# A change to a kernel

A Trainium2 kernel in raw Bass. Each change is traced through the code before it is run; then its result is given, and at the end why.

## The inputs

The reference program's inputs, by name, type and shape:

~~~text
x: float32 [4096, 128]
adj: float32 [4096, 4096]
L0_gnn_W_l: float32 [128, 128]
L0_gnn_W_r: float32 [128, 128]
L0_gnn_W_h: float32 [128, 128]
L0_gnn_W_g: float32 [128, 128]
L0_gnn_gamma: float32 [1]
L1_gnn_d_list: float32 [3, 4096]
L1_gnn_weight: float32 [128, 128]
L1_gnn_filt: float32 [3, 4096]
L1_gnn_bias: float32 [128]
~~~

## The kernel

This version passes the check below. Parts that the changes do not touch are left out, as marked.

~~~python
import concourse.bass as bass
from concourse import mybir
from contextlib import ExitStack
def preln_attention_graph_kernel(nc, x, adj, w_l, w_r, w_h, w_g, gamma, d_list, weight, filt, bias, out):
    f32, f32r = mybir.dt.float32, mybir.dt.float32r
    ALU, ACT, AX = mybir.AluOpType, mybir.ActivationFunctionType, mybir.AxisListType
    N, D = x.shape
    P = 128
    SQ = 32
    NQ = P // SQ
    TILES = N // P
    HALF = N // 2
    SEG = HALF // NQ
    HT = TILES // 2
    EPS = 1e-5
    ROWS = 512
    BLOCKS = ROWS // SQ
    CT = ROWS // P
    GC = HALF // ROWS
    UT = 2
    UNITS = HT // UT
    UE = UT * ROWS
    LU = 4
    LOADS = UNITS // LU
    NT, NH, NL = 4, 8, 4
    LOAD_INC = 16 * NQ
    POOL_E = 704
    RT = 4
    RG = HT // RT
    GROUPS = ((0, (0, 1), False),
              (1, (1, 0), True),
              (1, (1,), False),
              (0, (0, 1), True),
              (1, (1, 0), False),
              (0, (0,), False))
    FIRST_VISIT = [GC * sum(len(x[1]) for x in GROUPS[:g]) for g in range(len(GROUPS))]
    QR = 256
    QCH = N // QR
    QT = QR // P
    SG = 1024
    SUNITS = QT * (N // SG)
    PK = 2
    PUNITS = TILES // PK
    NPT = 4
    ctx = ExitStack()
    with ctx:
        def sb(name, shape, dt=f32):
            return ctx.enter_context(nc.sbuf_tensor(name, shape, dt))
        def sem(name):
            return ctx.enter_context(nc.semaphore(name))
        stat_hi = sb("stat_hi", [P, TILES, D], f32r)
        stat_lo = sb("stat_lo", [P, TILES, D], f32r)
# ... lines 53 to 55 left out
        raw = sb("raw", [P, 2 * QT * N])
# ... lines 57 to 62 left out
        xw_hi = keyT_hi.rearrange("p (t d) -> p t d", d=D)
        xw_lo = keyT_lo.rearrange("p (t d) -> p t d", d=D)
        adj_hi = [split[:, i * UE:(i + 1) * UE] for i in range(NH)]
        adj_lo = [split[:, (NH + i) * UE:(NH + i + 1) * UE] for i in range(NL)]
        LE = LU * UE
        adj_in = [raw[:, 0:LE], raw[:, 2 * LE:3 * LE]]
        turned = [raw[:, LE + i * UE:LE + (i + 1) * UE] for i in range(NT)]
        xwT = raw[:, 3 * LE:3 * LE + HALF]
        yT = raw[:, 3 * LE + HALF:3 * LE + 2 * HALF]
# ... lines 72 to 83 left out
        bias_sb = sb("bias_sb", [P, CT, D])
# ... lines 85 to 90 left out
        nmax = sb("nmax", [P, 2, QT])
        rsum = sb("rsum", [P, 2, QT])
        coef = sb("coef", [P, 2, QT])
        uT = sb("uT", [P, ROWS])
        bt_half, btT = uT[:, 0:QR], uT[:, QR:2 * QR]
        hn = sb("hn", [P, CT, D])
        zrow = hn
        h2T = sb("h2T", [P, ROWS])
        outb = sb("outb", [P, CT, D])
        bank = [ctx.enter_context(nc.psum_tensor(f"bank{i}", [P, 2 * 512], f32)) for i in range(4)]
        sco_ps = [bank[0], bank[1]]
        pT_ps = [bank[2][:, 0:512], bank[2][:, 512:1024], bank[3][:, 512:1024]]
        pv_ps = bank[3][:, 0:512]
        q_ps = bank[3][:, 512:512 + QR]
        one = [bank[i // 2][:, 512 * (i % 2):512 * (i % 2) + 512] for i in range(8)]
        acc_ps, dual_ps = bank[0], bank[1]
        row_ps, h2_ps, xw_ps = one[4], one[5], one[6]
        st_ps = [one[7], one[6]]
        x_in = sem("x_in"); resid_in = sem("resid_in"); w_in = sem("w_in")
        ident_set = sem("ident_set"); ident_ok = sem("ident_ok")
        dve_step = sem("dve_step")
        stats_ok = sem("stats_ok"); norm_ok = sem("norm_ok"); srow_ok = sem("srow_ok"); products_ok = sem("products_ok")
        key_hi_ok = sem("key_hi_ok")
        pe_setup = sem("pe_setup")
        var_ok = sem("var_ok"); std_ok = sem("std_ok")
        h_ok = sem("h_ok"); hT_ps = sem("hT_ps"); keyT_done = sem("keyT_done"); stat_done = sem("stat_done")
        q_raw = sem("q_raw"); q_split = sem("q_split"); qh_ok = sem("qh_ok")
        sco_raw = sem("sco_raw"); sco_out = sem("sco_out"); max_ok = sem("max_ok"); exp_ok = sem("exp_ok")
        pT_raw = sem("pT_raw"); pT_hi_ok = sem("pT_hi_ok"); pT_ok = sem("pT_ok"); pv_unit = sem("pv_unit")
        bt_half_ok = sem("bt_half_ok"); bt_ok = sem("bt_ok"); att_raw = sem("att_raw"); att_ok = sem("att_ok")
        adj_loaded = [sem(f"adj_loaded{i}") for i in range(LOADS)]
        adj_turned = sem("adj_turned"); hi_ok = sem("hi_ok"); lo_dve = sem("lo_dve"); lo_pool = sem("lo_pool")
        unit_done = sem("unit_done")
        acc_out = sem("acc_out"); dual_out = sem("dual_out"); rows_raw = sem("rows_raw"); rows_ok = sem("rows_ok")
        var2_ok = sem("var2_ok"); std2_ok = sem("std2_ok"); hn_ok = sem("hn_ok")
        h2_raw = sem("h2_raw"); h2T_ok = sem("h2T_ok"); xw_raw = sem("xw_raw"); xw_out = sem("xw_out")
        y_ok = sem("y_ok"); part_raw = sem("part_raw"); part_ok = sem("part_ok")
        st_raw = sem("st_raw"); z_ok = sem("z_ok"); st_hi = sem("st_hi"); st_lo = sem("st_lo")
        out_ready = sem("out_ready"); stored = sem("stored")
        from_one = {"scalar": (acc_out, dual_out, h2T_ok, xw_out), "vector": (rows_ok, y_ok, part_ok, out_ready),
                    "tensor": (rows_raw, h2_raw, part_raw, xw_raw), "sync": (stored,)}
        def start_counts(eng, name):
            for s in from_one[name]:
                eng.sem_inc(s, 1)
        def wait(eng, s, value):
            if isinstance(value, int) and value <= 0:
                return
            eng.wait_ge(s, value + 1 if any(s is x for xs_ in from_one.values() for x in xs_) else value)
        def passes(eng, chunk, flush):
            last = None
            for g in range(len(GROUPS)):
                chunk(g, 0, last)
                with eng.Fori(1, GC) as k:
                    chunk(g, k, (g, k - 1))
                last = (g, GC - 1)
            flush(last)
        def visit_number(g, k, j):
            return FIRST_VISIT[g] + len(GROUPS[g][1]) * k + j
        def ahead(before, plan, u):
            for pos, step in plan:
                if pos == u:
                    step()
        def at(c, size):
            return slice(c, c + size) if isinstance(c, int) else bass.ds(c, size)
        def stacked(t2d, b):
            return t2d[:, P * b:P * (b + 1)]
        def key_columns(kT, g):
            v = kT.rearrange("p (h q b s) -> p h b q s", h=2, q=NQ, s=SQ)
            return v[:, g // (HT // 4), 4 * (g % (HT // 4)):4 * (g % (HT // 4)) + 4]
        def stacked_rows(yh, q):
            return yh.rearrange("p (b q s) -> p q b s", q=NQ, s=SQ)[:, at(q, 1)].rearrange("p q b s -> p (q b) s")
        def tile_of(t3d, t):
            return t3d[:, t, :] if isinstance(t, int) else t3d[:, bass.ds(t, 1), :].rearrange("p a d -> p (a d)")
        W_LOADS = 5 + 1 + CT + 2 * 2 * NQ
        block = ctx.enter_context(nc.Block())
        @block.sync
        def _(sp):
            start_counts(sp, "sync")
            xq = x.rearrange("(h q b s) d -> h q s b d", h=2, q=NQ, s=SQ)
            for h in range(2):
                for q in range(NQ):
                    sp.dma_start(xs[SQ * q:SQ * (q + 1), HT * h:HT * (h + 1), :], xq[h, q]).then_inc(x_in, 16)
            for t, w in ((wl_sb, w_l), (wr_sb, w_r), (wh_sb, w_h), (wg_sb, w_g), (w1_sb[:, :], weight)):
                sp.dma_start(t, w[:, :]).then_inc(w_in, 16)
            sp.dma_start(gamma_sb[:, :], gamma[None, :].to_broadcast([P, 1])).then_inc(w_in, 16)
            for t in range(CT):
                sp.dma_start(bias_sb[:, t, :], bias[None, :].to_broadcast([P, D])).then_inc(w_in, 16)
            for t, w in ((dl, d_list), (fl, filt)):
                for h in range(2):
                    for q in range(NQ):
                        sp.dma_start(t[HT * h:HT * (h + 1), :, SQ * q:SQ * (q + 1)],
                                     w.rearrange("j (h q b s) -> h q b j s", h=2, q=NQ, s=SQ)[h, q]).then_inc(w_in, 16)
            sp.dma_start(resid[:, :, :], x.rearrange("(t p) d -> p t d", p=P)).then_inc(resid_in, 16)
            av = adj.rearrange("(c a r) (h q l w) -> q h c l r a w", a=BLOCKS, r=SQ, h=2, q=NQ, l=LOADS)
            ov = out.rearrange("(c t p) d -> c p t d", t=CT, p=P)
            def load(g, k, j, l, rows):
                cols = GROUPS[g][1]
                v = visit_number(g, k, j)
                if isinstance(v, int) and v == 0:
                    sp.wait_ge(pT_raw, PUNITS * (QCH - 1 + l))
                else:
                    wait(sp, adj_turned, UNITS * v + LU * l - (LOADS - 1) * LU)
                dst = adj_in[l].rearrange("p (a w) -> p a w", a=BLOCKS)
                for q in reversed(range(NQ)):
                    src = av[q, cols[j], at(rows, 1), l]
                    sp.dma_start(dst[SQ * q:SQ * (q + 1)], src.rearrange("c r a w -> (c r) a w"))\
                      .then_inc(adj_loaded[l], 16)
            def store(g, k):
                n = GC * (g - 4) + k
                wait(sp, out_ready, n + 1)
                sp.dma_start(ov[at(GC * GROUPS[g][0] + k, 1)].rearrange("c p t d -> (c p) t d"), outb[:, :, :])\
                  .then_inc(stored, 16)
            def chunk(g, k, after):
                rows = GC * GROUPS[g][0] + k
                if not isinstance(k, int):
                    rows = sp.snap(rows)
                for j in range(len(GROUPS[g][1])):
                    for l in range(LOADS):
                        load(g, k, j, l, rows)
                if after and after[0] >= 4:
                    store(*after)
            passes(sp, chunk, lambda after: store(*after))
            wait(sp, stored, 16 * 2 * GC)
        @block.gpsimd
        def _(pool):
            nc.gpsimd.memset(eps_sb[:, :], EPS).then_inc(ident_ok, 1)
            nc.gpsimd.memset(ident[:, :], 0.0).then_inc(ident_set, 1)
            pool.wait_ge(ident_set, 1)
            nc.gpsimd.affine_select(out=ident[:, :], in_=ident[:, :], compare_op=ALU.not_equal, fill=1.0,
                                    base=0, pattern=[[-1, P]], channel_multiplier=1).then_inc(ident_ok, 1)
            def chunk(g, k, after):
                for j in range(len(GROUPS[g][1])):
                    for u in range(UNITS):
                        n = UNITS * visit_number(g, k, j) + u
                        wait(pool, hi_ok, n + 1)
                        wait(pool, unit_done, n - NL + 1)
                        nc.gpsimd.tensor_tensor(adj_lo[u % NL][:, 0:POOL_E], turned[u % NT][:, 0:POOL_E],
                                                adj_hi[u % NH][:, 0:POOL_E].bitcast(f32), ALU.subtract)\
                          .then_inc(lo_pool, 1)
            passes(pool, chunk, lambda after: None)
        @block.vector
        def _(dve):
            start_counts(dve, "vector")
            count = [0]
            def link(ins):
                count[0] = count[0] + 1
                ins.then_inc(dve_step, 1)
                dve.wait_ge(dve_step, count[0])
            def mean_and_var(t0, t1):
                m = [mom[:, i, t0:t1] for i in range(6)]
                s = stats[:, t0:t1, :]
                link(nc.vector.tensor_tensor(m[0], s[:, :, 1], s[:, :, 4], ALU.add))
                link(nc.vector.tensor_tensor(m[1], s[:, :, 1], s[:, :, 4], ALU.subtract))
                link(nc.vector.tensor_tensor(m[3], s[:, :, 2], s[:, :, 5], ALU.add))
                link(nc.vector.tensor_scalar(m[2], m[0], 0.5, None, ALU.mult))
                link(nc.vector.scalar_tensor_tensor(m[4], m[1], 0.25, m[1], ALU.mult, ALU.mult))
                return nc.vector.scalar_tensor_tensor(m[5], m[3], 1.0 / D, m[4], ALU.mult, ALU.add)
            dve.wait_ge(x_in, 16 * 2 * NQ)
            with dve.Fori(0, TILES - 3, 4) as t0:
                for t in range(4):
                    nc.vector.bn_stats(tile_of(stats, t0 + t), tile_of(xs, t0 + t)).then_inc(stats_ok, 1)
            dve.wait_ge(stats_ok, TILES)
            mean_and_var(0, TILES).then_inc(var_ok, 1)
            dve.wait_ge(std_ok, 1)
            link(nc.vector.reciprocal(mom[:, 1, :], mom[:, 0, :]))
            with dve.Fori(0, TILES - 3, 4) as t0:
                for t in range(4):
                    nc.vector.tensor_scalar(tile_of(xs, t0 + t), tile_of(xs, t0 + t), mom[:, 2, at(t0 + t, 1)],
                                            mom[:, 1, at(t0 + t, 1)], ALU.subtract, ALU.mult).then_inc(norm_ok, 1)
            dve.wait_ge(norm_ok, TILES)
            G = TILES // 4
            for g in range(4):
                h = xs[:, G * g:G * (g + 1), :]
                nc.vector.tensor_scalar(h, h, 0.0, None, ALU.max).then_inc(h_ok, 1)
            for g in range(4):
                dve.wait_ge(stat_done, g + 1)
# ... lines 267 to 272 left out
            link(nc.vector.tensor_tensor(srow, fl[:, 0, :], fl[:, 1, :], ALU.add))
            nc.vector.tensor_tensor(srow, srow, fl[:, 2, :], ALU.add).then_inc(srow_ok, 1)
            dve.wait_ge(pe_setup, 1)
            nc.vector.tensor_copy(wT[:, :, :], one[0][:, 0:3 * D].rearrange("p (a d) -> p a d", a=3))\
# ... lines 277 to 282 left out
            for g in range(TILES // 4):
# ... lines 284 to 286 left out
                ps = one[2 + g % 2].rearrange("p (b q s) -> p b q s", b=4, q=NQ)
                nc.vector.tensor_tensor(lo, ps, hi.bitcast(f32), ALU.subtract).then_inc(keyT_done, 1)
            dve.wait_ge(resid_in, 16)
            def q_part(c):
                wait(dve, qh_ok, c + 1)
                nc.vector.tensor_tensor(q_lo, q_ps, q_hi.bitcast(f32), ALU.subtract).then_inc(q_split, 1)
            def score_part(c, h):
                wait(dve, pT_raw, PUNITS * (c - 1))
                for u in range(SUNITS):
                    wait(dve, sco_raw, SUNITS * c + u + 1)
# ... lines 297 to 306 left out
            def prob_part(c):
                for u in range(PUNITS):
                    n = PUNITS * c + u
                    wait(dve, pT_hi_ok, n + 1)
                    s = probT[:, u % NPT]
                    nc.vector.tensor_tensor(s[:, :, 1, :], pT_ps[u % 3].rearrange("p (k r) -> p k r", k=PK),
                                            s[:, :, 0, :].bitcast(f32), ALU.subtract).then_inc(pT_ok, 1)
                wait(dve, bt_half_ok, c + 1)
                nc.vector.tensor_tensor(btT, pv_ps[:, 0:QR], bt_half, ALU.add).then_inc(bt_ok, 1)
            def att_part(c, h, base):
                wait(dve, exp_ok, c + 1)
                count[0] = base
                link(nc.vector.reciprocal(coef[:, h, :], rsum[:, h, :]))
                link(nc.vector.tensor_scalar(coef[:, h, :], coef[:, h, :], gamma_sb[:, 0:1], None, ALU.mult))
                wait(dve, att_raw, c + 1)
                for t in range(QT):
                    r = tile_of(resid, QT * c + t)
                    last = nc.vector.scalar_tensor_tensor(r, pv_ps[:, D * t:D * (t + 1)], coef[:, h, t:t + 1], r,
                                                          ALU.mult, ALU.add)
                last.then_inc(att_ok, 1)
# ... lines 327 to 333 left out
            def step(c, h):
                score_part(c + 1, 1 - h)
                att_part(c - 1, 1 - h, base0 + 2 * (c - 1))
                q_part(c + 2)
                prob_part(c)
# ... lines 339 to 346 left out
            att_part(c + 1, 0, base0 + 2 * (c + 1))
            prob_part(c + 2)
            att_part(c + 2, 1, base0 + 2 * (c + 2))
            dve.wait_ge(att_ok, QCH)
            def turn(v, u):
                n = UNITS * v + u
                l = u // LU
                if u % LU == 0:
                    wait(dve, adj_loaded[l], LOAD_INC * (v + 1))
                wait(dve, hi_ok, n - NT + 1)
                wait(dve, lo_pool, n - NT + 1)
                src = adj_in[l].rearrange("p (a b s) -> p b a s", a=BLOCKS, s=SQ)[:, UT * (u % LU):UT * (u % LU) + UT]
                dst = turned[u % NT].rearrange("p (b a s) -> p b a s", b=UT, s=SQ)
                nc.vector.transpose(dst, src).then_inc(adj_turned, 1)
            def low(v, u):
                n = UNITS * v + u
                wait(dve, hi_ok, n + 1)
                wait(dve, unit_done, n - NL + 1)
                nc.vector.tensor_tensor(adj_lo[u % NL][:, POOL_E:], turned[u % NT][:, POOL_E:],
                                        adj_hi[u % NH][:, POOL_E:].bitcast(f32), ALU.subtract).then_inc(lo_dve, 1)
            LN_LINKS = 1 + 5 + 1
            base_rows = count[0]
            def rows_first(c):
                count[0] = base_rows + LN_LINKS * c
                wait(dve, rows_raw, c + 1)
                r = resid[:, at(CT * c, CT), :]
                wait(dve, h2_raw, c)
                nc.vector.tensor_tensor(hn[:, :, :], row_ps.rearrange("p (t d) -> p t d", t=CT), r, ALU.add)\
                  .then_inc(rows_ok, 1)
                wait(dve, rows_ok, c + 1)
                for t in range(CT):
                    nc.vector.bn_stats(stats[:, t, :], hn[:, t, :])
                link(nc.vector.tensor_tensor(r, hn[:, :, :], bias_sb[:, :, :], ALU.add))
                mean_and_var(0, CT).then_inc(var2_ok, 1)
            def rows_second(c):
                count[0] = base_rows + LN_LINKS * c + 6
                wait(dve, std2_ok, c + 1)
                link(nc.vector.reciprocal(mom[:, 1, 0:CT], mom[:, 0, 0:CT]))
                for t in range(CT):
                    last = nc.vector.tensor_scalar(hn[:, t, :], hn[:, t, :], mom[:, 2, t:t + 1], mom[:, 1, t:t + 1],
                                                   ALU.subtract, ALU.mult)
                last.then_inc(hn_ok, 1)
            def add_y(k):
                wait(dve, acc_out, 2 * GC + k + 1)
                y = stacked_rows(yT, k)
                nc.vector.tensor_tensor(y, uT[:, :].rearrange("p (b s) -> p b s", s=SQ), y, ALU.add).then_inc(y_ok, 1)
            def add_part(k):
                wait(dve, part_raw, k + 1)
                r = resid[:, at(CT * k, CT), :]
                nc.vector.tensor_tensor(r, h2_ps.rearrange("p (t d) -> p t d", t=CT), r, ALU.add).then_inc(part_ok, 1)
            def rows_out(g, k):
                n = GC * (g - 4) + k
                wait(dve, rows_raw, 2 * GC + n + 1)
                wait(dve, stored, 16 * n)
                nc.vector.tensor_tensor(outb[:, :, :], row_ps.rearrange("p (t d) -> p t d", t=CT),
                                        resid[:, at(CT * (GC * GROUPS[g][0] + k), CT), :], ALU.add).then_inc(out_ready, 1)
            def restack(g, i):
                m = RG * g + i
                ps = st_ps[i % 2].rearrange("p (t d) -> p t d", t=RT)
                t0 = HT * GROUPS[g][0] + RT * i
                if g < 2:
                    dve.wait_ge(st_hi, m + 1)
                    nc.vector.tensor_tensor(xw_lo[:, t0:t0 + RT, :], ps, xw_hi[:, t0:t0 + RT, :].bitcast(f32),
                                            ALU.subtract).then_inc(st_lo, 1)
                else:
                    dve.wait_ge(st_raw, m + 1)
                    dve.wait_ge(st_lo, m)
                    for t in range(RT):
                        last = nc.vector.tensor_scalar(zrow[:, t, :], ps[:, t, :], scale[:, t0 + t:t0 + t + 1], None,
                                                       ALU.mult)
                    last.then_inc(z_ok, 1)
                    dve.wait_ge(st_hi, m + 1)
                    nc.vector.tensor_tensor(stat_lo[:, t0:t0 + RT, :], zrow[:, :, :],
                                            stat_hi[:, t0:t0 + RT, :].bitcast(f32), ALU.subtract).then_inc(st_lo, 1)
            def plan_of(after, g):
                if not after:
                    return []
                a, k = after
                first, second = {1: (4, 5), 2: (3, 3)}.get(g, (6, 8)) if a < g else (6, 8)
                plan = []
                if a < 2:
                    c = GC * a + k
                    plan = [(first, lambda: rows_first(c)), (second, lambda: rows_second(c))]
                elif a == 2:
                    plan = [(4, lambda: add_y(k))]
                elif a == 3:
                    plan = [(7, lambda: add_part(k))]
                else:
                    plan = [(6, lambda: rows_out(a, k))]
                if a < g and a < 4:
                    start, by = {0: (8, 1), 1: (3, 0), 2: (5, 1), 3: (6, 1)}[a]
                    plan += [(start + by * i, lambda i=i: restack(a, i)) for i in range(RG)]
                return plan
            turn(0, 0)
            def chunk(g, k, after):
                plan = plan_of(after, g)
                for j in range(len(GROUPS[g][1])):
                    v = visit_number(g, k, j)
                    for u in range(UNITS):
                        ahead(after, plan, UNITS * j + u)
                        if u < UNITS - 1:
                            turn(v, u + 1)
                        elif not (g == len(GROUPS) - 1 and isinstance(k, int) and k == GC - 1):
                            turn(v + 1, 0)
                        low(v, u)
            def flush(after):
                rows_out(*after)
            last = None
            for g in range(len(GROUPS)):
                chunk(g, 0, last)
                end = GC if g < len(GROUPS) - 1 else GC - 1
                with dve.Fori(1, end) as k:
                    chunk(g, k, (g, k - 1))
                if end < GC:
                    chunk(g, GC - 1, (g, GC - 2))
                last = (g, GC - 1)
            flush(last)
        @block.scalar
        def _(act):
# ... lines 466 to 469 left out
            G = TILES // 4
            for g in range(4):
                act.wait_ge(h_ok, g + 1)
                nc.scalar.activation(stat_hi[:, G * g:G * (g + 1), :], xs[:, G * g:G * (g + 1), :],
                                     ACT.Copy).then_inc(stat_done, 1)
            for g in range(TILES // 4):
                act.wait_ge(hT_ps, g + 1)
                hi = key_columns(keyT_hi, g)
                ps = one[2 + g % 2].rearrange("p (b q s) -> p b q s", b=4, q=NQ)
                nc.scalar.activation(hi, ps, ACT.Copy).then_inc(key_hi_ok, 1)
            def q_part(c):
                wait(act, q_raw, c + 1)
                wait(act, sco_raw, SUNITS * c)
                nc.scalar.activation(q_hi, q_ps, ACT.Copy).then_inc(qh_ok, 1)
            def exp_part(c, h):
                wait(act, max_ok, c + 1)
                for t in range(QT):
                    last = nc.scalar.activation(scores[:, h, t, :], scores[:, h, t, :], ACT.Exp,
                                                bias=nmax[:, h, t:t + 1], scale=-1.0, accum_out=rsum[:, h, t:t + 1])
                last.then_inc(exp_ok, 1)
            def prob_part(c):
                for u in range(PUNITS):
                    n = PUNITS * c + u
                    wait(act, pT_raw, n + 1)
                    wait(act, pv_unit, n - NPT + 1)
                    nc.scalar.activation(probT[:, u % NPT][:, :, 0, :],
                                         pT_ps[u % 3].rearrange("p (k r) -> p k r", k=PK), ACT.Copy)\
                      .then_inc(pT_hi_ok, 1)
                wait(act, pv_unit, PUNITS * (c + 1))
                nc.scalar.activation(bt_half, pv_ps[:, QR:2 * QR], ACT.Copy).then_inc(bt_half_ok, 1)
            q_part(0)
            q_part(1)
            exp_part(0, 0)
            def step(c, h):
                q_part(c + 2)
                prob_part(c)
                exp_part(c + 1, 1 - h)
# ... lines 507 to 513 left out
            prob_part(QCH - 1)
            def take(g, k):
                o = GC * g + k
                wait(act, unit_done, UNITS * (visit_number(g, k, len(GROUPS[g][1]) - 1) + 1))
                src = acc_ps[:, at(512 * (k % 2), 512)]
                if g == 3:
                    wait(act, st_raw, RG * 3)
                    nc.scalar.activation(stacked_rows(yT, k), src.rearrange("p (b s) -> p b s", s=SQ), ACT.Copy)\
                      .then_inc(acc_out, 1)
                    return
                if g < 2:
                    wait(act, rows_raw, o)
                elif g == 2:
                    wait(act, rows_raw, 2 * GC)
                    wait(act, y_ok, k)
                else:
                    wait(act, y_ok, GC)
                    wait(act, rows_raw, 2 * GC + GC * (g - 4) + k)
                nc.scalar.activation(uT[:, :], src, ACT.Copy).then_inc(acc_out, 1)
            def take_dual(g, k):
                src = dual_ps[:, at(512 * (k % 2), 512)]
                if g == 1:
                    dst, src = stacked_rows(yT, k), src.rearrange("p (b s) -> p b s", s=SQ)
                else:
                    dst = h2T[:, :]
                    wait(act, xw_raw, 2 * GC)
                    wait(act, part_raw, k)
                wait(act, unit_done, UNITS * (visit_number(g, k, len(GROUPS[g][1]) - 1) + 1))
                nc.scalar.activation(dst, src, ACT.Copy).then_inc(dual_out, 1)
            def std2(c):
                wait(act, var2_ok, c + 1)
                nc.scalar.activation(mom[:, 0, 0:CT], mom[:, 5, 0:CT], ACT.Sqrt, bias=eps_sb[:, 0:1]).then_inc(std2_ok, 1)
            def relu_out(c):
                wait(act, h2_raw, c + 1)
                wait(act, xw_raw, c)
                nc.scalar.activation(h2T[:, :], h2_ps, ACT.Relu).then_inc(h2T_ok, 1)
            def take_xw(g, k):
                wait(act, xw_raw, GC * g + k + 1)
                if g == 1:
                    wait(act, st_raw, RG)
                nc.scalar.activation(stacked_rows(xwT, k), xw_ps.rearrange("p (b s) -> p b s", s=SQ), ACT.Copy)\
                  .then_inc(xw_out, 1)
            def restack(g, i):
                m = RG * g + i
                t0 = HT * GROUPS[g][0] + RT * i
                if g < 2:
                    act.wait_ge(st_raw, m + 1)
                    nc.scalar.activation(xw_hi[:, t0:t0 + RT, :], st_ps[i % 2].rearrange("p (t d) -> p t d", t=RT),
                                         ACT.Copy).then_inc(st_hi, 1)
                else:
                    act.wait_ge(z_ok, m - 2 * RG + 1)
                    nc.scalar.activation(stat_hi[:, t0:t0 + RT, :], zrow[:, :, :], ACT.Copy).then_inc(st_hi, 1)
            def plan_of(after, g):
                if not after:
                    return []
                a, k = after
                c = GC * a + k
                if a < 2:
                    at_take, at_std, at_relu, at_xw = ({1: (2, 4, 6, 7), 2: (3, 3, 3, 3)}.get(g) if a < g
                                                       else (3, 7, 11, 13))
                    plan = [(at_take, lambda: take(a, k))]
                    if a == 1:
                        plan += [(at_take, lambda: take_dual(a, k))]
                    plan += [(at_std, lambda: std2(c)), (at_relu, lambda: relu_out(c)), (at_xw, lambda: take_xw(a, k))]
                elif a == 2:
                    plan = [(3, lambda: take(a, k))]
                elif a == 3:
                    plan = [(3, lambda: take(a, k)), (3, lambda: take_dual(a, k))]
                else:
                    plan = [(3, lambda: take(a, k))]
                if a < g and a < 4:
                    start, by = {0: (8, 1), 1: (3, 0), 2: (6, 1), 3: (7, 1)}[a]
                    plan += [(start + by * i, lambda i=i: restack(a, i)) for i in range(RG)]
                return plan
            def chunk(g, k, after):
                plan = plan_of(after, g)
                for j in range(len(GROUPS[g][1])):
                    for u in range(UNITS):
                        ahead(after, plan, UNITS * j + u)
                        n = UNITS * visit_number(g, k, j) + u
                        wait(act, adj_turned, n + 1)
                        wait(act, unit_done, n - NH + 1)
                        nc.scalar.activation(adj_hi[u % NH], turned[u % NT], ACT.Copy).then_inc(hi_ok, 1)
            passes(act, chunk, lambda after: take(*after))
        @block.tensor
        def _(pe):
            start_counts(pe, "tensor")
            mm, tr = nc.tensor.matmul, nc.tensor.transpose
            pe.wait_ge(ident_ok, 2)
            pe.wait_ge(w_in, 16 * W_LOADS)
            for i, w in enumerate((wl_sb, wr_sb, wh_sb)):
                last = tr(one[0][:, D * i:D * (i + 1)], w, ident[:, :])
            last.then_inc(pe_setup, 1)
            for g in range(TILES // 4):
                pe.wait_ge(h_ok, g // 2 + 1)
                wait(pe, keyT_done, g - 1)
                for b in range(4):
                    last = tr(one[2 + g % 2][:, P * b:P * (b + 1)], xs[:, 4 * g + b, :], ident[:, :])
# ... lines 612 to 618 left out
            def queries(c):
                wait(pe, q_split, c)
                wait(pe, pT_ok, PUNITS * (c - 2))
                k_hi, k_lo = keyT_hi[:, at(QR * c, QR)], keyT_lo[:, at(QR * c, QR)]
                mm(q_ps, g_hi[:, :], k_hi, start=True, stop=False)
                mm(q_ps, g_hi[:, :], k_lo, start=False, stop=False)
                mm(q_ps, g_lo[:, :], k_hi, start=False, stop=True).then_inc(q_raw, 1)
            def score_part(c):
                wait(pe, q_split, c + 1)
                for u in range(SUNITS):
                    wait(pe, sco_out, SUNITS * c + u - 1)
                    t, g = u // (N // SG), u % (N // SG)
                    for a, k, s, e in ((q_hi, keyT_hi, True, False), (q_hi, keyT_lo, False, False),
                                       (q_lo, keyT_hi, False, True)):
                        for j in range(2):
                            col = SG * g + 512 * j
                            last = mm(sco_ps[u % 2][:, 512 * j:512 * (j + 1)], a[:, P * t:P * (t + 1)],
                                      k[:, col:col + 512], start=s, stop=e)
                    last.then_inc(sco_raw, 1)
            def prob_turn(c, h, u):
                n = PUNITS * c + u
                wait(pe, pT_ok, n - 2 if u >= 3 else PUNITS * c)
                if u == 2:
                    wait(pe, q_split, c + 3 if not isinstance(c, int) or c + 3 <= QCH else QCH)
                for k in range(PK):
                    for t in range(QT):
                        last = tr(pT_ps[u % 3][:, QR * k + P * t:QR * k + P * (t + 1)],
                                  stacked(scores[:, h, t, :], PK * u + k), ident[:, :])
                last.then_inc(pT_raw, 1)
            def prob_use(c, u):
                wait(pe, pT_ok, PUNITS * c + u + 1)
                for k in range(PK):
                    b = PK * u + k
# ... lines 652 to 660 left out
            def prob_part(c, h):
                wait(pe, exp_ok, c + 1)
                prob_turn(c, h, 0)
                prob_turn(c, h, 1)
                prob_turn(c, h, 2)
                wait(pe, att_ok, c)
                for u in range(PUNITS):
                    prob_use(c, u)
                    if u + 3 < PUNITS:
                        prob_turn(c, h, u + 3)
            def att_rows(c):
                wait(pe, bt_ok, c + 1)
                for t in range(QT):
                    last = mm(pv_ps[:, D * t:D * (t + 1)], btT[:, P * t:P * (t + 1)], whg[:, :], start=True, stop=True)
                last.then_inc(att_raw, 1)
            pe.wait_ge(products_ok, 2)
            pe.wait_ge(keyT_done, TILES // 4)
            queries(0)
            score_part(0)
# ... lines 680 to 683 left out
            def step(c, h):
                score_part(c + 1)
                att_rows(c - 1)
                queries(c + 2)
                prob_part(c, h)
            with pe.Fori(1, QCH - 4, 2) as c:
                step(c, 1)
                step(c + 1, 0)
            c = QCH - 3
            step(c, 1)
            score_part(c + 2)
            att_rows(c)
            prob_part(c + 1, 0)
            att_rows(c + 1)
            prob_part(c + 2, 1)
            att_rows(c + 2)
            stats_of = ((stat_hi, stat_lo), (stat_hi, stat_lo), (xw_hi, xw_lo), (xw_hi, xw_lo),
                        (stat_hi, stat_lo), (stat_hi, stat_lo))
            dual_stats_of = {1: (xw_hi, xw_lo), 3: (stat_hi, stat_lo)}
            def unit(g, k, j, u, acc, dual):
                n = UNITS * visit_number(g, k, j) + u
                cols = GROUPS[g][1]
                wait(pe, lo_pool, n + 1)
                wait(pe, lo_dve, n + 1)
                if isinstance(k, int) and k == 0 and g in (1, 3, 4) and j == 1:
                    wait(pe, st_lo, RG * {1: 0, 3: 2, 4: 3}[g] + UT * u // RT + 1)
                for b in range(UT):
                    t = HT * cols[j] + UT * u + b
                    hi, lo = adj_hi[u % NH][:, ROWS * b:ROWS * (b + 1)], adj_lo[u % NL][:, ROWS * b:ROWS * (b + 1)]
                    begin, end = u == 0 and b == 0, u == UNITS - 1 and b == UT - 1
                    if dual is not None:
                        s_hi, s_lo = dual_stats_of[g]
                        mm(dual, s_hi[:, t, :], hi, start=begin, stop=False)
                        mm(dual, s_hi[:, t, :], lo, start=False, stop=False)
                        mm(dual, s_lo[:, t, :], hi, start=False, stop=end)
                    s_hi, s_lo = stats_of[g]
                    mm(acc, s_hi[:, t, :], hi, start=begin and j == 0, stop=False)
                    mm(acc, s_hi[:, t, :], lo, start=False, stop=False)
                    last = mm(acc, s_lo[:, t, :], hi, start=False, stop=end and j == len(cols) - 1)
                last.then_inc(unit_done, 1)
            def sum_rows(g, k):
                wait(pe, acc_out, GC * g + k + 1)
                if g < 2:
                    wait(pe, rows_ok, GC * g + k)
                else:
                    wait(pe, out_ready, GC * (g - 4) + k)
                for t in range(CT):
                    last = tr(row_ps[:, P * t:P * (t + 1)], uT[:, P * t:P * (t + 1)], ident[:, :])
                last.then_inc(rows_raw, 1)
            def part_rows(k):
                wait(pe, dual_out, GC + k + 1)
                wait(pe, part_ok, k)
                for t in range(CT):
                    last = tr(h2_ps[:, P * t:P * (t + 1)], h2T[:, P * t:P * (t + 1)], ident[:, :])
                last.then_inc(part_raw, 1)
            def norm_cols(c):
                wait(pe, hn_ok, c + 1)
                wait(pe, h2T_ok, c)
                for t in range(CT):
                    last = tr(h2_ps[:, P * t:P * (t + 1)], hn[:, t, :], ident[:, :])
                last.then_inc(h2_raw, 1)
            def times_weight(c):
                wait(pe, h2T_ok, c + 1)
                wait(pe, xw_out, c)
                mm(xw_ps, w1_sb[:, :], h2T[:, :], start=True, stop=True).then_inc(xw_raw, 1)
            def restack(g, i):
                m = RG * g + i
                if i == 0:
                    if g < 2:
                        wait(pe, xw_out, GC * (g + 1))
                    elif g == 2:
                        wait(pe, y_ok, GC)
                    else:
                        wait(pe, acc_out, 4 * GC)
                wait(pe, st_lo, m - 1)
                for t in range(RT):
                    last = tr(st_ps[i % 2][:, P * t:P * (t + 1)], stacked(xwT if g < 2 else yT, RT * i + t), ident[:, :])
                last.then_inc(st_raw, 1)
            def plan_of(after, g):
                if not after:
                    return []
                a, k = after
                c = GC * a + k
                plan = []
                if a < 2:
                    at_rows, at_norm, at_weight = {1: (2, 5, 6), 2: (0, 0, 0)}.get(g) if a < g else (3, 8, 11)
                    plan = [(at_rows, lambda: sum_rows(a, k)), (at_norm, lambda: norm_cols(c)),
                            (at_weight, lambda: times_weight(c))]
                elif a == 3:
                    plan = [(5, lambda: part_rows(k))]
                elif a > 3:
                    plan = [(4, lambda: sum_rows(a, k))]
                if a < g and a < 4:
                    start, by = {0: (7, 1), 1: (0, 0), 2: (4, 1), 3: (5, 1)}[a]
                    plan += [(start + by * i, lambda i=i: restack(a, i)) for i in range(RG)]
                    if a == 1:
                        plan += [(0, lambda: pe.wait_ge(st_lo, 2 * RG))]
                return plan
            def chunk(g, k, after):
                plan = plan_of(after, g)
                acc = acc_ps[:, at(512 * (k % 2), 512)]
                wait(pe, acc_out, GC * g + k - 1)
                for j in range(len(GROUPS[g][1])):
                    dual = None
                    if GROUPS[g][2] and j == 1:
                        dual = dual_ps[:, at(512 * (k % 2), 512)]
                        wait(pe, dual_out, GC * (g // 2) + k - 1)
                    for u in range(UNITS):
                        ahead(after, plan, UNITS * j + u)
                        unit(g, k, j, u, acc, dual)
            passes(pe, chunk, lambda after: sum_rows(*after))
_INS = ['x', 'adj', 'L0_gnn_W_l', 'L0_gnn_W_r', 'L0_gnn_W_h', 'L0_gnn_W_g', 'L0_gnn_gamma', 'L1_gnn_d_list',
        'L1_gnn_weight', 'L1_gnn_filt', 'L1_gnn_bias']
_OUTS = [((4096, 128), 'float32')]
def kernel(**inputs):
# ... lines 799 to 804 left out
    for name in _INS:
        a = _np.ascontiguousarray(inputs[name])
        arrays[f"in_{name}_dram"] = a
        args.append(nc.dram_tensor(f"in_{name}_dram", a.shape, _mybir.dt.from_np(a.dtype), kind="ExternalInput").ap())
    for i, (shape, dtype) in enumerate(_OUTS):
        dt = _mybir.dt.from_np(_np.dtype(dtype))
        args.append(nc.dram_tensor(f"out_{i}_dram", shape, dt, kind="ExternalOutput").ap())
# ... lines 812 to 815 left out
~~~

## The check

Each version is built for the chip and then run in the instruction-level simulator with its race detector on. The run must end, and the outputs must be finite and agree with the reference within bounds. A version can fail by a data race, a semaphore race, a deadlock, NaN or inf, wrong values, a read of memory that it has not written, or a refusal by the build. The simulator fills memory that was never written with NaN and refuses most reads of bytes that still belong to an earlier tile.

## Change 1, to the kernel above

~~~diff
--- before.py
+++ after.py
@@ -25,6 +25,8 @@
     NT, NH, NL = 4, 8, 4
     LOAD_INC = 16 * NQ
     POOL_E = 704
+    POOL_E_SINGLE = 832
+    WHOLE = (1, 5)
     RT = 4
     RG = HT // RT
     GROUPS = ((0, (0, 1), False),
@@ -33,6 +35,7 @@
               (0, (0, 1), True),
               (1, (1, 0), False),
               (0, (0,), False))
+    DUAL = [[x[2] and j == len(x[1]) - 1 for j in range(len(x[1]))] for x in GROUPS]
     FIRST_VISIT = [GC * sum(len(x[1]) for x in GROUPS[:g]) for g in range(len(GROUPS))]
     QR = 256
     QCH = N // QR
@@ -97,6 +100,11 @@
         zrow = hn
         h2T = sb("h2T", [P, ROWS])
         outb = sb("outb", [P, CT, D])
+        WT = UT * len(WHOLE)
+        xwT_tiles, yT_tiles = (t[:, 0:WT * D].rearrange("p (t d) -> p t d", d=D) for t in (xwT, yT))
+        h_whole = [yT_tiles, outb]
+        xw_whole = [xwT_tiles, outb]
+        z_whole = [xwT_tiles, bias_sb]
         bank = [ctx.enter_context(nc.psum_tensor(f"bank{i}", [P, 2 * 512], f32)) for i in range(4)]
         sco_ps = [bank[0], bank[1]]
         pT_ps = [bank[2][:, 0:512], bank[2][:, 512:1024], bank[3][:, 512:1024]]
@@ -125,6 +133,7 @@
         var2_ok = sem("var2_ok"); std2_ok = sem("std2_ok"); hn_ok = sem("hn_ok")
         h2_raw = sem("h2_raw"); h2T_ok = sem("h2T_ok"); xw_raw = sem("xw_raw"); xw_out = sem("xw_out")
         y_ok = sem("y_ok"); part_raw = sem("part_raw"); part_ok = sem("part_ok")
+        whole_ok = sem("whole_ok")
         st_raw = sem("st_raw"); z_ok = sem("z_ok"); st_hi = sem("st_hi"); st_lo = sem("st_lo")
         out_ready = sem("out_ready"); stored = sem("stored")
         from_one = {"scalar": (acc_out, dual_out, h2T_ok, xw_out), "vector": (rows_ok, y_ok, part_ok, out_ready),
@@ -146,6 +155,10 @@
             flush(last)
         def visit_number(g, k, j):
             return FIRST_VISIT[g] + len(GROUPS[g][1]) * k + j
+        def is_whole(g, j, u):
+            return u in WHOLE and not DUAL[g][j]
+        def split_count(g, j, u):
+            return 2 if u and is_whole(g, j, u - 1) else 1
         def ahead(before, plan, u):
             for pos, step in plan:
                 if pos == u:
@@ -182,7 +195,6 @@
                                      w.rearrange("j (h q b s) -> h q b j s", h=2, q=NQ, s=SQ)[h, q]).then_inc(w_in, 16)
             sp.dma_start(resid[:, :, :], x.rearrange("(t p) d -> p t d", p=P)).then_inc(resid_in, 16)
             av = adj.rearrange("(c a r) (h q l w) -> q h c l r a w", a=BLOCKS, r=SQ, h=2, q=NQ, l=LOADS)
-            ov = out.rearrange("(c t p) d -> c p t d", t=CT, p=P)
             def load(g, k, j, l, rows):
                 cols = GROUPS[g][1]
                 v = visit_number(g, k, j)
@@ -195,11 +207,6 @@
                     src = av[q, cols[j], at(rows, 1), l]
                     sp.dma_start(dst[SQ * q:SQ * (q + 1)], src.rearrange("c r a w -> (c r) a w"))\
                       .then_inc(adj_loaded[l], 16)
-            def store(g, k):
-                n = GC * (g - 4) + k
-                wait(sp, out_ready, n + 1)
-                sp.dma_start(ov[at(GC * GROUPS[g][0] + k, 1)].rearrange("c p t d -> (c p) t d"), outb[:, :, :])\
-                  .then_inc(stored, 16)
             def chunk(g, k, after):
                 rows = GC * GROUPS[g][0] + k
                 if not isinstance(k, int):
@@ -207,9 +214,7 @@
                 for j in range(len(GROUPS[g][1])):
                     for l in range(LOADS):
                         load(g, k, j, l, rows)
-                if after and after[0] >= 4:
-                    store(*after)
-            passes(sp, chunk, lambda after: store(*after))
+            passes(sp, chunk, lambda after: None)
             wait(sp, stored, 16 * 2 * GC)
         @block.gpsimd
         def _(pool):
@@ -218,15 +223,30 @@
             pool.wait_ge(ident_set, 1)
             nc.gpsimd.affine_select(out=ident[:, :], in_=ident[:, :], compare_op=ALU.not_equal, fill=1.0,
                                     base=0, pattern=[[-1, P]], channel_multiplier=1).then_inc(ident_ok, 1)
+            def add_whole(dst, hi, lo, half):
+                for w, u in enumerate(WHOLE):
+                    t = HT * half + UT * u
+                    nc.gpsimd.tensor_tensor(dst[half][:, UT * w:UT * (w + 1), :], hi[:, t:t + UT, :].bitcast(f32),
+                                            lo[:, t:t + UT, :].bitcast(f32), ALU.add).then_inc(whole_ok, 1)
+            pool.wait_ge(keyT_done, 1)
+            add_whole(h_whole, stat_hi, stat_lo, 1)
+            pool.wait_ge(pT_raw, PUNITS * QCH)
+            add_whole(h_whole, stat_hi, stat_lo, 0)
             def chunk(g, k, after):
                 for j in range(len(GROUPS[g][1])):
+                    e = POOL_E if DUAL[g][j] else POOL_E_SINGLE
                     for u in range(UNITS):
+                        if g == 2 and isinstance(k, int) and u == UNITS - 1:
+                            pool.wait_ge(st_lo, 2 * RG)
+                            add_whole(xw_whole, xw_hi, xw_lo, 0)
+                        if is_whole(g, j, u):
+                            continue
                         n = UNITS * visit_number(g, k, j) + u
                         wait(pool, hi_ok, n + 1)
                         wait(pool, unit_done, n - NL + 1)
-                        nc.gpsimd.tensor_tensor(adj_lo[u % NL][:, 0:POOL_E], turned[u % NT][:, 0:POOL_E],
-                                                adj_hi[u % NH][:, 0:POOL_E].bitcast(f32), ALU.subtract)\
-                          .then_inc(lo_pool, 1)
+                        nc.gpsimd.tensor_tensor(adj_lo[u % NL][:, 0:e], turned[u % NT][:, 0:e],
+                                                adj_hi[u % NH][:, 0:e].bitcast(f32), ALU.subtract)\
+                          .then_inc(lo_pool, split_count(g, j, u))
             passes(pool, chunk, lambda after: None)
         @block.vector
         def _(dve):
@@ -353,17 +373,22 @@
                 l = u // LU
                 if u % LU == 0:
                     wait(dve, adj_loaded[l], LOAD_INC * (v + 1))
-                wait(dve, hi_ok, n - NT + 1)
-                wait(dve, lo_pool, n - NT + 1)
+                if u in WHOLE:
+                    wait(dve, unit_done, n - NT + 1)
+                else:
+                    wait(dve, hi_ok, n - NT + 1)
+                    wait(dve, lo_pool, n - NT + 1)
                 src = adj_in[l].rearrange("p (a b s) -> p b a s", a=BLOCKS, s=SQ)[:, UT * (u % LU):UT * (u % LU) + UT]
                 dst = turned[u % NT].rearrange("p (b a s) -> p b a s", b=UT, s=SQ)
                 nc.vector.transpose(dst, src).then_inc(adj_turned, 1)
-            def low(v, u):
+            def low(g, j, v, u):
                 n = UNITS * v + u
+                e = POOL_E if DUAL[g][j] else POOL_E_SINGLE
                 wait(dve, hi_ok, n + 1)
                 wait(dve, unit_done, n - NL + 1)
-                nc.vector.tensor_tensor(adj_lo[u % NL][:, POOL_E:], turned[u % NT][:, POOL_E:],
-                                        adj_hi[u % NH][:, POOL_E:].bitcast(f32), ALU.subtract).then_inc(lo_dve, 1)
+                nc.vector.tensor_tensor(adj_lo[u % NL][:, e:], turned[u % NT][:, e:],
+                                        adj_hi[u % NH][:, e:].bitcast(f32), ALU.subtract)\
+                  .then_inc(lo_dve, split_count(g, j, u))
             LN_LINKS = 1 + 5 + 1
             base_rows = count[0]
             def rows_first(c):
@@ -448,7 +473,8 @@
                             turn(v, u + 1)
                         elif not (g == len(GROUPS) - 1 and isinstance(k, int) and k == GC - 1):
                             turn(v + 1, 0)
-                        low(v, u)
+                        if not is_whole(g, j, u):
+                            low(g, j, v, u)
             def flush(after):
                 rows_out(*after)
             last = None
@@ -540,6 +566,11 @@
                     wait(act, part_raw, k)
                 wait(act, unit_done, UNITS * (visit_number(g, k, len(GROUPS[g][1]) - 1) + 1))
                 nc.scalar.activation(dst, src, ACT.Copy).then_inc(dual_out, 1)
+            ov = out.rearrange("(c t p) d -> c p t d", t=CT, p=P)
+            def store(g, k):
+                wait(act, out_ready, GC * (g - 4) + k + 1)
+                nc.scalar.dma_start(ov[at(GC * GROUPS[g][0] + k, 1)].rearrange("c p t d -> (c p) t d"),
+                                    outb[:, :, :]).then_inc(stored, 16)
             def std2(c):
                 wait(act, var2_ok, c + 1)
                 nc.scalar.activation(mom[:, 0, 0:CT], mom[:, 5, 0:CT], ACT.Sqrt, bias=eps_sb[:, 0:1]).then_inc(std2_ok, 1)
@@ -555,13 +586,22 @@
                   .then_inc(xw_out, 1)
             def restack(g, i):
                 m = RG * g + i
-                t0 = HT * GROUPS[g][0] + RT * i
+                half = GROUPS[g][0]
+                t0 = HT * half + RT * i
+                rows = st_ps[i % 2].rearrange("p (t d) -> p t d", t=RT) if g < 2 else zrow
                 if g < 2:
                     act.wait_ge(st_raw, m + 1)
+                else:
+                    act.wait_ge(z_ok, m - 2 * RG + 1)
+                for w, u in enumerate(WHOLE):
+                    if UT * u // RT == i and g > 0:
+                        t = UT * u - RT * i
+                        nc.scalar.activation((xw_whole if g < 2 else z_whole)[half][:, UT * w:UT * (w + 1), :],
+                                             rows[:, t:t + UT, :], ACT.Copy)
+                if g < 2:
                     nc.scalar.activation(xw_hi[:, t0:t0 + RT, :], st_ps[i % 2].rearrange("p (t d) -> p t d", t=RT),
                                          ACT.Copy).then_inc(st_hi, 1)
                 else:
-                    act.wait_ge(z_ok, m - 2 * RG + 1)
                     nc.scalar.activation(stat_hi[:, t0:t0 + RT, :], zrow[:, :, :], ACT.Copy).then_inc(st_hi, 1)
             def plan_of(after, g):
                 if not after:
@@ -580,7 +620,7 @@
                 elif a == 3:
                     plan = [(3, lambda: take(a, k)), (3, lambda: take_dual(a, k))]
                 else:
-                    plan = [(3, lambda: take(a, k))]
+                    plan = [(3, lambda: take(a, k)), (7, lambda: store(a, k))]
                 if a < g and a < 4:
                     start, by = {0: (8, 1), 1: (3, 0), 2: (6, 1), 3: (7, 1)}[a]
                     plan += [(start + by * i, lambda i=i: restack(a, i)) for i in range(RG)]
@@ -590,11 +630,17 @@
                 for j in range(len(GROUPS[g][1])):
                     for u in range(UNITS):
                         ahead(after, plan, UNITS * j + u)
+                        if is_whole(g, j, u):
+                            continue
                         n = UNITS * visit_number(g, k, j) + u
                         wait(act, adj_turned, n + 1)
                         wait(act, unit_done, n - NH + 1)
-                        nc.scalar.activation(adj_hi[u % NH], turned[u % NT], ACT.Copy).then_inc(hi_ok, 1)
-            passes(act, chunk, lambda after: take(*after))
+                        nc.scalar.activation(adj_hi[u % NH], turned[u % NT], ACT.Copy)\
+                          .then_inc(hi_ok, split_count(g, j, u))
+            def flush(after):
+                take(*after)
+                store(*after)
+            passes(act, chunk, flush)
         @block.tensor
         def _(pe):
             start_counts(pe, "tensor")
@@ -699,16 +745,29 @@
             att_rows(c + 2)
             stats_of = ((stat_hi, stat_lo), (stat_hi, stat_lo), (xw_hi, xw_lo), (xw_hi, xw_lo),
                         (stat_hi, stat_lo), (stat_hi, stat_lo))
+            whole_of = (h_whole, h_whole, xw_whole, xw_whole, z_whole, z_whole)
+            whole_made = {(0, 0): 2, (0, 1): 0, (3, 0): 4}
             dual_stats_of = {1: (xw_hi, xw_lo), 3: (stat_hi, stat_lo)}
             def unit(g, k, j, u, acc, dual):
                 n = UNITS * visit_number(g, k, j) + u
                 cols = GROUPS[g][1]
-                wait(pe, lo_pool, n + 1)
-                wait(pe, lo_dve, n + 1)
+                whole = is_whole(g, j, u)
+                if whole:
+                    wait(pe, adj_turned, n + 1)
+                    if isinstance(k, int) and (g, j) in whole_made:
+                        wait(pe, whole_ok, whole_made[g, j] + WHOLE.index(u) + 1)
+                else:
+                    wait(pe, lo_pool, n + 1)
+                    wait(pe, lo_dve, n + 1)
                 if isinstance(k, int) and k == 0 and g in (1, 3, 4) and j == 1:
                     wait(pe, st_lo, RG * {1: 0, 3: 2, 4: 3}[g] + UT * u // RT + 1)
                 for b in range(UT):
                     t = HT * cols[j] + UT * u + b
+                    if whole:
+                        w = UT * WHOLE.index(u) + b
+                        last = mm(acc, whole_of[g][cols[j]][:, w, :], turned[u % NT][:, ROWS * b:ROWS * (b + 1)],
+                                  start=False, stop=False)
+                        continue
                     hi, lo = adj_hi[u % NH][:, ROWS * b:ROWS * (b + 1)], adj_lo[u % NL][:, ROWS * b:ROWS * (b + 1)]
                     begin, end = u == 0 and b == 0, u == UNITS - 1 and b == UT - 1
                     if dual is not None:
~~~

### Trace

1. Hunks in order.
- `POOL_E_SINGLE`=832, `WHOLE`=(1,5), `DUAL` (true at (1,1) and (3,1)).
- Aliases, 4 tiles each: `h_whole`=[yT,outb], `xw_whole`=[xwT,outb], `z_whole`=[xwT,bias_sb]; semaphore `whole_ok`.
- `is_whole`, `split_count`: units 2 and 6 add 2 on non-dual visits.
- SP: `store` removed, with its wait on `out_ready` and increment of `stored`.
- Pool: `add_whole` three times, split point `e`, whole units skipped.
- DVE: `turn` waits on `unit_done` for u=1,5; `low` skipped.
- ACT: `store` at position 7 and in `flush`; extra copies in `restack`; whole units skipped.
- PE: whole units read `turned` and the whole tiles in fp32.

2. Constants. N=4096, TILES=32, HT=16, GC=4, UNITS=8, UE=1024, LE=4096, RG=4, QCH=16, PUNITS=16, FIRST_VISIT=[0,8,16,20,28,36], 40 visits. `xwT` is raw[12288:14336], `yT` is raw[14336:16384]. No allocation is added.

3. Counts of `hi_ok`, `lo_pool`, `lo_dve` in visit 0: after units 0,2,3,4,6,7 the values are 1,3,4,5,7,8. Waits for n+1 on split units need 1,3,4,5,7,8. `turn` for u=0,2,3,4,6,7 needs n-3, unit u-4: u=0 needs the previous visit's unit 4 (5), u=2 its unit 6 (7), u=3 its unit 7 (8), u=4,6,7 need 1,3,4. The jumped values 2 and 6 belong to u=5 and u=1, which now use `unit_done`. Every visit, dual or not, totals 8. No wait value is stepped over.

4. `turned[1]` is the slot of both units 1 and 5. `wait(dve, unit_done, n - NT + 1)`: turn(0,5) needs 2, PE unit 1 done. Can PE get there? Unit 1 needs `adj_turned`≥2 and `whole_ok`≥3, unit 0 needs low(0,0), all earlier. On a dual visit `unit_done` implies `lo_pool` and `lo_dve`, and `lo_pool` implies `hi_ok`, so all readers of the slot are covered. The whole matmul uses `start=False`, and unit 0 always opened `acc`. Both operands are fp32 SBUF, output 512 columns.

5. `h_whole[1]`=`outb`. Pool waits `keyT_done`≥1 and reads tiles 18,19,26,27. DVE passed `stat_done`≥4 before, so `stat_hi` is complete. The writes of `stat_lo` are in lines 267 to 272, left out; their completion link is not visible. PE reads at (0,j=1) and (1,j=0); the wait for `whole_ok`≥1,2 is at (0,k=0).

6. `h_whole[0]`=yT[0:512]. Pool waits `pT_raw`≥256, after the last transpose of `scores`. `whole_ok` goes to 3,4, which matches `whole_made[0,0]`=2. PE reads it only in group 0, since (1,1) is dual. The next writer, take_dual(1,0), waits `unit_done` past visit 9. Ordered.

7. `xw_whole[1]`=`outb`, written by ACT restack(1,i) for i=0 (u=1, t=2) and i=2 (u=5, t=2), during chunk (2,0). It follows `st_raw`≥5, which PE raises after all group 1 units. PE reads after `pe.wait_ge(st_lo, 2 * RG)`. The extra copy carries no increment; `st_hi` rides on the next ACT instruction, and the Trainium skill (PSUM — Partial Sum Buffer) states that the ScalarE queue is strict FIFO. The chain is `st_hi`, DVE subtract, `st_lo`. The same chain frees `st_ps` and `zrow`. Whether the detector credits the earlier copy through that increment, the Trainium skill does not say.

8. `xw_whole[0]`=xwT[0:512], written by Pool at (2,0,u=7) after `st_lo`≥8. The last readers of `xwT`, PE restack(1,·), precede `st_raw`, `st_hi`, `st_lo`. `whole_ok` goes to 5,6; PE at (3,0,j=0) waits 4+1 and 4+2. Consistent. DVE issues restack(1,·) at position 3 of that chunk, needing no Pool unit beyond 0, so no cycle.

9. `z_whole[1]`=`bias_sb`, written by restack(2,0) and (2,2) in chunk (3,0) after `z_ok`≥1. The last DVE read is the linked add in `rows_first(7)`, in chunk (2,0). It is read at (4,j=0), after the `st_lo` waits of (3,0,j=1).

10. `z_whole[0]`=xwT, written by ACT restack(3,0) in chunk (4,0) after `z_ok`≥5, which follows PE `st_raw`≥13, later than all group 3 reads. Readers at (4,0,j=1) wait `st_lo`≥13 (u=1) and 15 (u=5). The Pool write of step 8 is ordered before through `whole_ok` and PE.

11. `outb` in `rows_out(4,0)`: it waits `rows_raw`≥9, from PE in chunk (4,1), after the last whole read at (3,3,j=1)... (3,1) is dual, so the last read of `xw_whole[1]` is in group 2. Either way it is earlier on PE.

12. `store` on ACT at position 7. `ahead` runs before the `continue`, so plans at the positions of whole units still fire. `rows_out` sits at DVE position 6 and needs PE `sum_rows` at position 4, which needs take at ACT position 3. ACT has issued the copy of unit 6 before blocking on `out_ready`; turn(v,6) is issued at DVE u=5. `rows_out` precedes turn(v,7). No cycle. In group 5 (8 units) position 7 exists.

13. `stored`. It starts at 1 from `start_counts(sp, "sync")`; waits are 16n+1. rows_out n=1 needs 17, the first store. Each later store follows `out_ready` n+1, which follows the wait for the previous store, so one DMA is in flight. Stores: chunks (4,1..3), (5,0), (5,1..3), flush, total 8; SP waits 129. Is the initial increment ordered with the DMA increments, now issued from ACT? `rows_out` n=0 has value `16 * n`: in chunk (4,k) under `Fori`, n is an expression, so DVE waits `stored`≥1, then raises `out_ready`, then ACT issues. The +1 therefore precedes every +16, and SP loads order it as well.

14. `adj_hi` and `adj_lo` reuse. ACT waits `unit_done`≥n-7, Pool and DVE ≥n-3, unchanged, and PE still adds 1 per unit. Pool writes [0:832], DVE [832:1024], disjoint, with the same `e`.

15. `adj_in` reloads wait `adj_turned`, whose count is unchanged. Does the `load` at v=0,l=0 (`pT_raw`≥240) or `turned` meet yT[0:512]? They lie below raw 12288.

16. Values. hi+lo rebuilds h and xw in fp32; the ACT copies take the unsplit rows; the tile index `UT * u` matches PE's `t`. Dual (3,1) still uses the split operands. `stop=end` falls on unit 7, a split unit. `ov[at(...)]` with a loop expression is now evaluated on ACT, which already uses `at(512 * (k % 2), 512)`; a DMA from the ACT queue is legal per the Trainium skill (DMA: Bandwidth & Descriptors).

17. Weighing. No count mismatch, cycle or unordered pair was found in the printed lines. The riskiest new accesses are the uncounted ACT copies in `restack`, closed by `.then_inc(st_hi, 1)` on the following instruction and `wait(pe, st_lo, ...)`, and Pool's read of `stat_lo` behind `pool.wait_ge(keyT_done, 1)`. A race report on one of these is the remaining risk. The forecast is a pass.

Verdict before the run: it passes the check (chance of passing: 69 in 100).

### Result

The version failed with a data race.

~~~text
RaceCondition: Single-core race (core 0)
WRITE(raw) without proper synchronization with prior op READ(raw) which is DVE instruction #600, but this WRITE is only synchronized with DVE instructions through #599.
Prior Instruction I-2162 : DVE TensorTensor wait:S[hi_ok]>=4 out=[dt.float32r@split_set+12096:[[12288, 128], [1, 192]]] in=[dt.float32@raw_set+8000:[[16384, 128], [1, 192]], dt.float32@split_set+3904:[[12288, 128], [1, 192]]] op=AluOpType.subtract  update:S[lo_dve]++1
[cut]
~~~

## Trying a fix

The read, `I-2162`, is `low` of visit 0, unit 3: raw 8000 is `turned[3]` from column 832, with `hi_ok`>=4. DVE itself rewrites that slot in `turn(0, 7)`. DVE issues turn(0,4), low 3 (#600), turn(0,5), low 4, turn(0,6), turn(0,7). Before the change, low 5 waited `hi_ok`>=6, hence turn(0,5), which follows #600. `if not is_whole(g, j, u):` drops that wait; low 4's `hi_ok`>=5 proves only turn(0,4), apparently #599. The waits in `turn` on `hi_ok` and `lo_pool` cover ACT and Pool readers, not DVE's. Units 3 and 7 of every non-dual visit lose this cover. A repair must order low n-4 before turn n; `lo_dve` at n-3 does so directly, and one line in `turn` mends both units.

~~~diff
--- before.py
+++ after.py
@@ -379,4 +379,5 @@
                     wait(dve, hi_ok, n - NT + 1)
                     wait(dve, lo_pool, n - NT + 1)
+                    wait(dve, lo_dve, n - NT + 1)
                 src = adj_in[l].rearrange("p (a b s) -> p b a s", a=BLOCKS, s=SQ)[:, UT * (u % LU):UT * (u % LU) + UT]
                 dst = turned[u % NT].rearrange("p (b a s) -> p b a s", b=UT, s=SQ)
~~~

The added wait covers the very read named. `lo_dve` follows the same counts as `hi_ok`, 1,3,4,5,7,8 per non-dual visit, so units 0,2,3,4,6,7 wait for exactly unit n-4, whose `low` stands earlier in DVE's stream: no cycle and no stepped-over value. Units 1 and 5 keep `unit_done`, which implies `lo_dve` on dual visits. The run stopped in visit 0, so a later fault around the aliases or the ACT stores may still be hidden. Chance of passing: 82 in 100.

The patched version passed the check.

The pass bears out the missing order; the patched version was not run on a chip. The `lo_dve` wait cures the fault at the slot. It gives up nothing of the change, though for units 0, 2, 4 and 6 a kept `low` already gave that order. Units 3 and 7 of every non-dual visit lose the wait of that `low`, yet not all of them are left unordered: visit 0's unit 3 has no earlier `low` on its slot, and where `rows_first` runs at position 6 it links before unit 7's `turn`.

## Why change 1 failed

The deciding rule comes from the message: the check wants a semaphore chain, or an explicit drain, between an earlier read and a later write, even when both run on DVE. `turn` never waited on `lo_dve`; in the passing kernel the waits of later `low` calls gave that chain by accident. The Trainium skill (VectorE: DVE Perf Modes) measures a same-engine read-after-write, cured by one intervening op. Here three intervene before a write-after-read, so chip harm is unlikely, though not settled.

The trace in hindsight. Step 3 listed what `turn` needs ("u=4,6,7 need 1,3,4") and closed on "No wait value is stepped over", checking counts only. Step 4 listed the readers of `turned[1]` alone. No step set the three readers of the other slots (ACT copy, Pool subtract, DVE `low`) against the two waits in `turn`. Step 1 noted "`low` skipped", yet the `wait(dve, hi_ok, n + 1)` inside it was never followed as a lost ordering. DVE program order was silently assumed sufficient.

Writing out the DVE stream, with the newest DVE instruction that each wait reaches, would have shown it.

Step 17's "No count mismatch, cycle or unordered pair" is false for the unordered pair; its counts and its lack of a cycle stand. Its two named risks, the uncounted ACT copies and Pool's read of `stat_lo`, stand unchanged in the patched version, which passed.

To carry over. When a change skips instructions in a rotating-buffer pipeline, list the waits that vanish with them, and for every slot check that each earlier reader, those on the writer's own engine included, is still ordered before the next write by a semaphore chain or an explicit drain.
